# A change to a kernel

A Trainium2 kernel in raw Bass. Each change is traced through the code before it is run; then its result is given, and at the end why.

## The inputs

From the reference program:

~~~python
kernel_name = 'mk_gnn_resnorm_d4_gnn_r8_13d2c7'
~~~

The reference program's inputs, by name, type and shape:

~~~text
x: float32 [6250, 48]
src: int32 [206250]
dst: int32 [206250]
edge_attr_40: float32 [206250, 40]
edge_type_8: int32 [206250]
edge_weight: float32 [206250]
edge_weight1: float32 [206250, 1]
node_type_119: int32 [6250]
node_vec: float32 [6250]
L0_gnn_weights: float32 [16, 48, 48]
L0_gnn_bias: float32 [48]
L1_gnn_W1: float32 [48, 40]
L1_gnn_b1: float32 [48]
L1_gnn_W2: float32 [48, 48]
L1_gnn_b2: float32 [48]
L1_gnn_emb: float32 [119, 32]
L1_gnn_adaptW: float32 [32, 32]
L1_gnn_gamma: float32 [48]
L1_gnn_beta: float32 [48]
L2_gnn_weight1: float32 [8, 48, 48]
L2_gnn_weight2: float32 [8, 48, 48]
L2_gnn_bias1: float32 [48]
L2_gnn_bias2: float32 [48]
L3_gnn_W: float32 [48, 48]
L3_gnn_b: float32 [48]
~~~

## The kernel

This version passes the check below. Parts that the changes do not touch are left out, as marked.

~~~python
import concourse.bass as bass
from concourse import mybir
from concourse.alu_op_type import AluOpType as ALU
from contextlib import ExitStack, contextmanager
F32 = mybir.dt.float32
BF16 = mybir.dt.bfloat16
FP8 = mybir.dt.float8e4
I32 = mybir.dt.int32
U8 = mybir.dt.uint8
U32 = mybir.dt.uint32
ACT = mybir.ActivationFunctionType
AX = mybir.AxisListType
P = 128
N = 6250
D = 48
# ... lines 16 to 18 left out
G = 4
NG = 404
T = G * NG
K = 16
R = 40
Z, EM = 119, 32
# ... lines 25 to 28 left out
NGS = 452
AHEAD = 4
R1 = R + 3
TWO = R1 + R
# ... lines 33 to 36 left out
MW = D + 1
# ... lines 38 to 45 left out
    def sem(name):
        held.append(nc.alloc_semaphore(name=f"{label}_{name}"))
        return held[-1]
# ... lines 49 to 52 left out
def wait_alone(eng, semaphore, value, passed):
    eng.wait_ge(semaphore, value)
    eng.sem_inc(passed, 1)
class CountingSort:
    def __init__(self, nc, sb, memory, name, sem, key, shared, place, block_of, first_of):
        self.nc, self.key, self.place, self.block_of, self.first_of = nc, key, place, block_of, first_of
# ... lines 59 to 125 left out
def gnn_kernel(nc, h, out):
# ... lines 127 to 138 left out
    with ctx:
        def keep_sem(name):
            return ctx.enter_context(nc.semaphore(name))
        def sb(name, shape, dt, c=ctx):
            return c.enter_context(nc.sbuf_tensor(name, shape, dt))
        passed_sp, passed_act, passed_dve, passed_pe, passed_pool = passed = [
            keep_sem(f"passed_{e}") for e in ("sp", "act", "dve", "pe", "pool")]
# ... lines 146 to 148 left out
        cutoff = sb("cutoff", [P, T], F32)
        place = [sb(f"place{n}", [P, T], I32) for n in (1, 2)]
        block_of = [sb(f"block_of{n}", [P, NGS + AHEAD], I32) for n in (1, 2)]
        first_of = [sb(f"first_of{n}", [P, NGS + AHEAD], F32) for n in (1, 2)]
# ... lines 153 to 156 left out
        before = sb("before", [P, G, G * P], F32)
        ones_w = sb("ones_w", [P, G * P], F32)
        eye = sb("eye", [P, P], F32)
# ... lines 160 to 166 left out
        with stage(nc, "clear") as (sem, c1):
# ... lines 168 to 173 left out
            s_zero, s_fill, s_clear, s_ones, s_eye0 = (
# ... lines 175 to 383 left out
        with stage(nc, "cast") as (sem, c3):
# ... lines 385 to 398 left out
            s_cast, s_sum, s_deg = sem("s_cast"), sem("s_sum"), sem("s_deg")
# ... lines 400 to 487 left out
def in_order(eng, done):
    count = [0]
    def step(instruction):
        count[0] += 1
        instruction.then_inc(done, 1)
        eng.wait_ge(done, count[0])
# ... lines 494 to 509 left out
def layer0(nc, h, sb, strips8, strip32, many, cheb, x_sb, outdeg, eye, passed, keys, cutoff, place,
           edges2, sorted1):
    passed_sp, passed_act, passed_dve, passed_pe, passed_pool = passed
    U = 7
    W3 = 3 * D
    with stage(nc, "cheb") as (sem, c4):
# ... lines 516 to 526 left out
        acc = [c4.enter_context(nc.psum_tensor(f"acc{u}", [P, 512], F32)) for u in range(U)]
# ... lines 528 to 540 left out
        with nc.Block() as block:
            @block.sync
            def _(sp):
                def load_wide(n0, j, first):
                    if not first:
                        wait_alone(sp, s_strip, n0 + j, passed_sp)
                    sp.dma_start(wide, strip32(j)).then_inc(s_wide, 16)
                def load(n0, rr, u, first):
                    if not first:
                        wait_alone(sp, s_strip, n0 + rr * U + u - U + 1, passed_sp)
                    sp.dma_start(cbuf[:, u, :].bitcast(U8), strips8[bass.ds(rr * U + u, 1), :, :].rearrange("o p c -> p (o c)")
                                 ).then_inc(s_c[u], 16)
                def keep(k, slot):
                    wait_alone(sp, s_term, NB * (k + 1), passed_sp)
# ... lines 555 to 588 left out
            def _(pe):
                def strip(slot, n_div, n, u):
                    pe.wait_ge(s_c[u], 16 * (n_div + 1))
                    wait_alone(pe, s_accfree, n + 1, passed_pe)
                    for s in range(NB):
                        mm = nc.tensor.matmul(acc[u][:, 0:W3], cbuf[:, u, s * P:(s + 1) * P],
                                              parts[:, slot, s, :], start=(s == 0), stop=(s == NB - 1))
                    mm.then_inc(s_strip, 1)
                def wide_strip(slot, n, u):
# ... lines 598 to 600 left out
                    for s in range(NB):
                        mm = nc.tensor.matmul(acc[u][:, 0:D], wide[:, s * P:(s + 1) * P], scaled[:, slot, s, :],
                                              start=(s == 0), stop=(s == NB - 1))
                    mm.then_inc(s_strip, 1)
# ... lines 605 to 624 left out
            def _(act):
# ... lines 626 to 628 left out
                def pack1(i, s, b, first):
# ... lines 630 to 634 left out
                    nc.scalar.activation(row[:, b, :], place[0][:, cols], ACT.Copy).then_inc(s_packed, 1)
                    act.dma_start(record[:, b, :, 0:R], h["attr"][:, cols, :]).then_inc(s_attr[b], 16)
# ... lines 637 to 657 left out
            def _(dve):
                step = in_order(dve, s_prep4)
                step(nc.vector.tensor_scalar(dis[:, :], outdeg[:, :], 1e-12, None, ALU.max))
                dve.sem_inc(s_root_in, 1)
# ... lines 662 to 665 left out
                step(nc.vector.tensor_scalar(dis_m1[:, :], dis[:, :], -1.0, None, ALU.mult))
                step(nc.vector.tensor_scalar(dis_m2[:, :], dis[:, :], -2.0, None, ALU.mult))
# ... lines 668 to 670 left out
                dve.sem_inc(s_accfree, U)
                def split(slot, b, u, n):
# ... lines 673 to 677 left out
                    nc.vector.tensor_scalar(v, blk(term), dis[:, bass.ds(b, 1)], None, ALU.mult).then_inc(s_v, 1)
# ... lines 679 to 681 left out
                    nc.vector.tensor_tensor(r[:, u, :], v, hi, ALU.subtract).then_inc(s_r, 1)
# ... lines 683 to 685 left out
                    nc.vector.tensor_tensor(lo, r[:, u, :], mid, ALU.subtract).then_inc(s_parts, 1)
                def block_of_term(k, rr, u, slot, scale):
# ... lines 688 to 690 left out
                    nc.vector.tensor_reduce(y[:, u, :], acc[u][:, 0:W3].rearrange("p (s f) -> p f s", f=D),
                                            AX.X, ALU.add).then_inc(s_y, 1)
                    dve.wait_ge(s_y, n + 1)
                    dve.sem_inc(s_accfree, 1)
                    t = term[:, slot, bass.ds(b, 1), :].rearrange("p o f -> p (o f)")
                    nc.vector.scalar_tensor_tensor(t, y[:, u, :], scale[:, bass.ds(b, 1)], t,
                                                   ALU.mult, ALU.subtract).then_inc(s_term, 1)
                    split(slot, b, u, n + NB)
                dve.sem_inc(s_term, NB)
                with dve.Fori(0, NB // U) as rr:
                    for u in range(U):
                        split(0, rr * U + u, u, rr * U + u)
                with dve.Fori(0, NB // U) as rr:
                    for u in range(U):
                        block_of_term(1, rr, u, 1, dis_m1)
                with dve.Fori(0, (K - 2) // 2) as m:
                    for odd in range(2):
                        wait_alone(dve, s_kept[odd], (m + 1) * 16, passed_dve)
                        with dve.Fori(0, NB // U) as rr:
                            for u in range(U):
                                block_of_term(m * 2 + 2 + odd, rr, u, odd, dis_m2)
    U = 4
    Q = K // 2
    with stage(nc, "out0") as (sem, c5):
# ... lines 715 to 721 left out
        turned = [[c5.enter_context(nc.psum_tensor(f"turned{a}{b}", [P, 512], F32)) for b in range(2)] for a in range(2)]
        acc = [c5.enter_context(nc.psum_tensor(f"acc5_{u}", [P, 512], F32)) for u in range(2)]
        s_t = [sem(f"s_t{u}") for u in range(U)]
        s_w0 = sem("s_w0")
        s_turn, s_copyA, s_copyB, s_out0, s_ofree, s_tfree = (
            sem("s_turn"), sem("s_copyA"), sem("s_copyB"), sem("s_out0"), sem("s_ofree"), sem("s_tfree"))
        s_ln0, s_sq0, s_sqi0 = sem("s_ln0"), sem("s_sq0"), sem("s_sqi0")
        def over_blocks(eng, body):
            with eng.Fori(0, NB // U) as i:
# ... lines 731 to 733 left out
        with nc.Block() as block:
            @block.sync
            def _(sp):
                sp.dma_start(w0[:, :, :], h["w0"]).then_inc(s_w0, 16)
                sp.dma_start(b0[:, :], h["b0"]).then_inc(s_w0, 16)
                sp.sem_inc(s_tfree, U)
                def load(i, b, u):
                    wait_alone(sp, s_tfree, b + 1, passed_sp)
# ... lines 742 to 745 left out
            def _(pe):
                pe.wait_ge(s_w0, 32)
                def body(i, b, u):
                    o = u % 2
                    pe.wait_ge(s_t[u], 16 * (i + 1))
                    for a in range(2):
                        for q in range(Q // 2):
                            tr = nc.tensor.transpose(turned[o][a][0:2 * D, q * P:(q + 1) * P],
                                                     tin[:, u, 2 * (a * Q // 2 + q):2 * (a * Q // 2 + q) + 2, :]
                                                     .rearrange("p k f -> p (k f)"), eye[:, :])
                        tr.then_inc(s_turn, 1)
                    pe.wait_ge(s_copyA, b + 1)
                    pe.wait_ge(s_copyB, b + 1)
                    pe.sem_inc(s_tfree, 1)
                    pe.wait_ge(s_ofree, b + 1)
                    for q in range(Q):
                        mm = nc.tensor.matmul(acc[o][:, 0:D], tT[:, o, q, :], w0[:, q, :], start=(q == 0), stop=(q == Q - 1))
                    mm.then_inc(s_out0, 1)
                over_blocks(pe, body)
            @block.scalar
            def _(act):
                def body(i, b, u):
                    act.wait_ge(s_turn, b * 2 + 1)
                    act.wait_ge(s_out0, b + 1)
                    nc.scalar.activation(tT[:, u % 2, 0:Q // 2, :].rearrange("p q c -> p (q c)"),
                                         turned[u % 2][0][0:2 * D, :], ACT.Copy).then_inc(s_copyA, 1)
                act.sem_inc(s_out0, 2)
# ... lines 773 to 776 left out
            def _(dve):
                dve.sem_inc(s_ofree, 2)
                def body(i, b, u):
                    dve.wait_ge(s_turn, b * 2 + 2)
                    dve.wait_ge(s_out0, b + 1)
                    nc.vector.tensor_copy(tT[:, u % 2, Q // 2:Q, :].rearrange("p q c -> p (q c)"),
                                          turned[u % 2][1][0:2 * D, :]).then_inc(s_copyB, 1)
                    dve.wait_ge(s_out0, b + 3)
                    nc.vector.tensor_tensor(o_sb[:, bass.ds(b, 1), :].rearrange("p o f -> p (o f)"),
                                            acc[u % 2][:, 0:D], b0[:, :], ALU.add).then_inc(s_ofree, 1)
# ... lines 787 to 790 left out
                step(nc.vector.scalar_tensor_tensor(x_sb[:, :, :], o_sb[:, :, :], 0.0, x_sb[:, :, :], ALU.max, ALU.add))
                def root(var):
                    dve.sem_inc(s_sqi0, 1)
                    dve.wait_ge(s_sq0, 1)
                normalize(nc, step, root, x_sb[:, :, :], sq[:, :, :], col, None)
def tables_of_layer1(nc, h, sb, z_table, u_table, x_sb, e_parts):
    with stage(nc, "tables") as (sem, c6):
        emb = sb("emb", [Z, 2 * EM], F32, c6)
        embT = sb("embT", [EM, Z], F32, c6)
        adapt = sb("adapt", [EM, EM], F32, c6)
        kind = sb("kind", [P, NB], I32, c6)
        mult = sb("mult", [P, NB], F32, c6)
        of_node = sb("of_node", [P, NB, 2 * EM], F32, c6)
        u_rows = sb("u_rows", [P, NB, UW], F32, c6)
        adapted = c6.enter_context(nc.psum_tensor("adapted", [P, 512], F32))
# ... lines 806 to 809 left out
        with nc.Block() as block:
            @block.sync
            def _(sp):
                sp.dma_start(emb[:, 0:EM], h["emb"]).then_inc(s_small, 16)
# ... lines 814 to 816 left out
                sp.dma_start(mult[:, :], h["mult"]).then_inc(s_kind, 16)
# ... lines 818 to 820 left out
                sp.wait_ge(s_node, 16 * NB)
                sp.wait_ge(s_rows6, 3)
                sp.dma_start(u_table.rearrange("(b p) f -> p b f", p=P), u_rows[:, :, :]).then_inc(s_tab6, 16)
                sp.wait_ge(s_tab6, 16)
            @block.tensor
            def _(pe):
                pe.wait_ge(s_small, 48)
                nc.tensor.matmul(adapted[0:Z, 0:EM], embT[:, :], adapt[:, :], start=True, stop=True).then_inc(s_adapted, 1)
            @block.gpsimd
            def _(pool):
                pool.wait_ge(s_ztab, 16)
                pool.wait_ge(s_kind, 32)
                for b in range(NB):
                    pool.indirect_dma_start(out=of_node[:, b, :], out_offset=None, in_=z_table,
                                            in_offset=bass.IndirectOffsetOnAxis(ap=kind[:, b:b + 1].bitcast(U32), axis=0)
                                            ).then_inc(s_node, 16)
            @block.vector
            def _(dve):
                dve.wait_ge(s_adapted, 1)
                nc.vector.tensor_copy(emb[:, EM:2 * EM], adapted[0:Z, 0:EM]).then_inc(s_emb, 1)
                dve.wait_ge(s_kind, 32)
                nc.vector.tensor_tensor(u_rows[:, :, 0:D], x_sb[:, :, :], wide_ap(mult[:, :]), ALU.mult).then_inc(s_rows6, 1)
                nc.vector.tensor_copy(u_rows[:, :, D:D + 1].rearrange("p b o -> p (b o)"), mult[:, :]).then_inc(s_rows6, 1)
                dve.wait_ge(s_node, 16 * NB)
                nc.vector.tensor_copy(u_rows[:, :, D + 1:UW], of_node[:, :, EM:2 * EM]).then_inc(s_rows6, 1)
                step = in_order(dve, s_chain6)
                rest = of_node[:, :, 0:EM]
                for n in range(3):
                    part = e_parts[:, :, n * EM:(n + 1) * EM]
                    step(nc.vector.tensor_copy(part, rest))
                    if n < 2:
                        step(nc.vector.tensor_tensor(rest, rest, part, ALU.subtract))
def gather_rows(pool, table, ring, got, g, slot, ring_slot, s_got):
    for j in range(G):
        pool.indirect_dma_start(
            out=got[:, slot, j, :], out_offset=None, in_=table,
            in_offset=bass.IndirectOffsetOnAxis(ap=ring[:, ring_slot, j:j + 1].bitcast(U32), axis=0)
        ).then_inc(s_got[slot], 16)
def layer1_edges(nc, h, sb, sorted1, table, e_parts, block_of, first_of, eye, agg, passed):
    passed_sp, passed_act, passed_dve, passed_pe, passed_pool = passed
    U = 4
    with stage(nc, "edges1") as (sem, c7):
        rec = sb("rec", [P, U, G, R1], F32, c7)
# ... lines 864 to 890 stand in the diff
        s_silu = sem("s_silu")
        s_gatep = sem("s_gatep")
        s_e = sem("s_e")
        s_prod = sem("s_prod")
# ... lines 895 to 905 stand in the diff
            return i + (u + n) // U, (u + n) % U
        with nc.Block() as block:
            @block.sync
            def _(sp):
                sp.dma_start(w1[:, :], h["l1_w1"]).then_inc(s_const, 16)
                sp.dma_start(w2[:, :], h["l1_w2"]).then_inc(s_const, 16)
                sp.dma_start(b1[:, :], h["l1_b1"]).then_inc(s_const, 16)
                def load(g, u):
                    sp.dma_start(rec[:, u, :, :].rearrange("p j f -> p (j f)"),
                                 sorted1[bass.ds(g * SLOTS, SLOTS), :].rearrange("(p j) f -> p (j f)", p=P)
                                 ).then_inc(s_rec[u], 16)
# ... lines 917 to 923 stand in the diff
                    sp.wait_ge(s_rec[u], 16 * (NGS // U + 1))
            @block.gpsimd
            def _(pool):
                pool.iota(lanes[:, :], pattern=[[1, P]], base=0, channel_multiplier=0,
                          allow_small_or_imprecise_dtypes=True).then_inc(s_lanes, 1)
                def body(i, g, u):
                    wait_alone(pool, s_ring, g + 1, passed_pool)
                    wait_alone(pool, s_used, g + 1, passed_pool)
                    gather_rows(pool, table, ring, got, g, u, u, s_got)
                loop(pool, body)
# ... lines 934 to 1067 stand in the diff
    with stage(nc, "edges2") as (sem, c9):
        rec = sb("rec9", [P, U, G, R2], F32, c9)
        onehot = sb("onehot9", [P, U, G, P], F32, c9)
        ring = sb("ring9", [P, U, G], I32, c9)
        rel = sb("rel9", [P, U, G], F32, c9)
        lanes = sb("lanes9", [P, P], F32, c9)
        got = sb("got9", [P, U, G, D], F32, c9)
        sum_p = [c9.enter_context(nc.psum_tensor(f"sum9_{n}", [P, 512], F32)) for n in range(2)]
        s_rec = [sem(f"s_rec9_{u}") for u in range(U)]
        s_got = [sem(f"s_got9_{u}") for u in range(U)]
        s_ring, s_rel, s_onehot = sem("s_ring9"), sem("s_rel9"), sem("s_onehot9")
        s_sum = sem("s_sum9")
        s_acc = sem("s_acc9")
        s_lanes, s_agg0 = sem("s_lanes9"), sem("s_agg0_9")
        def loop(eng, body):
            with eng.Fori(0, NGS // U) as i:
                for u in range(U):
                    body(i, i * U + u, u)
        with nc.Block() as block:
            @block.sync
            def _(sp):
                def load(g, u):
                    sp.dma_start(rec[:, u, :, :].rearrange("p j f -> p (j f)"),
                                 sorted2[bass.ds(g * SLOTS, SLOTS), :].rearrange("(p j) f -> p (j f)", p=P)
                                 ).then_inc(s_rec[u], 16)
                for u in range(U):
                    load(u, u)
                def body(i, g, u):
                    wait_alone(sp, s_onehot, g + 1, passed_sp)
                    load(g + U, u)
                loop(sp, body)
                for u in range(U):
                    sp.wait_ge(s_rec[u], 16 * (NGS // U + 1))
            @block.gpsimd
            def _(pool):
                pool.iota(lanes[:, :], pattern=[[1, P]], base=0, channel_multiplier=0,
                          allow_small_or_imprecise_dtypes=True).then_inc(s_lanes, 1)
                def body(i, g, u):
                    wait_alone(pool, s_ring, g + 1, passed_pool)
                    wait_alone(pool, s_sum, g + 1, passed_pool)
                    gather_rows(pool, table, ring, got, g, u, u, s_got)
                loop(pool, body)
            @block.tensor
            def _(pe):
                def body(i, g, u):
                    pe.wait_ge(s_onehot, g + 1)
                    pe.wait_ge(s_got[u], 16 * G * (i + 1))
                    pe.wait_ge(s_acc, g + 1)
                    for j in range(G):
                        mm = nc.tensor.matmul(sum_p[u % 2][:, 0:D], onehot[:, u, j, :], got[:, u, j, :],
                                              start=(j == 0), stop=(j == G - 1))
                    mm.then_inc(s_sum, 1)
                loop(pe, body)
            @block.vector
            def _(dve):
                dve.sem_inc(s_sum, U)
                dve.sem_inc(s_acc, 2)
# ... lines 1125 to 1127 left out
                def prepare(i, g, u):
                    dve.wait_ge(s_rec[u], 16 * (i + 1))
                    dve.wait_ge(s_sum, g + 1)
                    nc.vector.tensor_copy(ring[:, u, :], rec[:, u, :, 0:1].rearrange("p j o -> p (j o)")).then_inc(s_ring, 1)
                    nc.vector.tensor_scalar(rel[:, u, :], rec[:, u, :, 2:3].rearrange("p j o -> p (j o)"),
                                            first_of[:, bass.ds(g, 1)], None, ALU.subtract).then_inc(s_rel, 1)
                    dve.wait_ge(s_rel, g + 1)
                    for j in range(G):
                        one = nc.vector.tensor_scalar(onehot[:, u, j, :], lanes[:, :], rel[:, u, j:j + 1],
                                                      rec[:, u, j, 1:2], ALU.is_equal, ALU.mult)
                    one.then_inc(s_onehot, 1)
                for g in range(3):
                    prepare(0, g, g)
                def body(i, g, u):
                    prepare(i + (u + 3) // U, g + 3, (u + 3) % U)
                    blk = dve.value_load(block_of[0:1, bass.ds(g, 1)], min_val=0, max_val=NB - 1)
                    at = agg[:, bass.ds(blk, 1), :].rearrange("p o f -> p (o f)")
                    dve.wait_ge(s_sum, g + U + 1)
                    nc.vector.tensor_tensor(at, at, sum_p[u % 2][:, 0:D], ALU.add).then_inc(s_acc, 1)
                    dve.wait_ge(s_acc, g + 3)
                loop(dve, body)
def end_of_layer1(nc, h, sb, agg, x_sb):
    with stage(nc, "end1") as (sem, c8):
# ... lines 1151 to 1157 left out
        with nc.Block() as block:
# ... lines 1159 to 1168 left out
            def _(dve):
# ... lines 1170 to 1172 left out
                def root(var):
                    roots[0] += 1
                    dve.sem_inc(s_rti8, 1)
                    dve.wait_ge(s_rt8, roots[0])
                step(nc.vector.tensor_scalar(tot[:, :], agg[:, :, D:MW].rearrange("p b o -> p (b o)"), 1e-8, None, ALU.max))
                step(nc.vector.reciprocal(tot[:, :], tot[:, :]))
                step(nc.vector.tensor_tensor(y[:, :, :], agg[:, :, 0:D], wide_ap(tot[:, :]), ALU.mult))
                step(nc.vector.tensor_tensor(y[:, :, :], y[:, :, :], x_sb[:, :, :], ALU.add))
                normalize(nc, step, root, y[:, :, :], sq[:, :, :], col, None)
                step(nc.vector.tensor_tensor(y[:, :, :], y[:, :, :], row_ap(gamma[:, :]), ALU.mult))
                step(nc.vector.tensor_tensor(y[:, :, :], y[:, :, :], row_ap(beta[:, :]), ALU.add))
                step(nc.vector.tensor_tensor(x_sb[:, :, :], y[:, :, :], x_sb[:, :, :], ALU.add))
                normalize(nc, step, root, x_sb[:, :, :], sq[:, :, :], col, None)
def table_of_layer2(nc, h, sb, r_table, x_sb, eye, passed_pe):
    Q = NR // 2
    C = 4
    with stage(nc, "rtable") as (sem, c9):
# ... lines 1190 to 1193 left out
        w1 = sb("w1_9", [D, Q, 2 * D], F32, c9)
        w2 = sb("w2_9", [2 * D, Q, 2 * D], F32, c9)
        b1 = sb("b1_9", [2 * D, 1], F32, c9)
        turned = c9.enter_context(nc.psum_tensor("turned9", [P, 512], F32))
        hp = [c9.enter_context(nc.psum_tensor(f"hp9_{q}", [P, 512], F32)) for q in range(2)]
        rp = [c9.enter_context(nc.psum_tensor(f"rp9_{c}", [P, 512], F32)) for c in range(C)]
# ... lines 1200 to 1202 left out
        def chunks(eng, body):
            with eng.Fori(0, NB // C) as i:
                body(i, i * C, C)
            body(NB // C, NB - 1, 1)
        with nc.Block() as block:
            @block.sync
            def _(sp):
                sp.dma_start(w1[:, :, :], h["l2_w1"]).then_inc(s_c9, 16)
                sp.dma_start(w2[:, :, :], h["l2_w2"]).then_inc(s_c9, 16)
                sp.dma_start(b1[:, :], h["l2_b1"]).then_inc(s_c9, 16)
                def body(i, b0, n):
                    sp.wait_ge(s_rows9, i + 1)
                    sp.sem_inc(s_c9, 1)
                    dst = r_table.rearrange("(b p r) f -> p b (r f)", p=P, r=NR)[:, bass.ds(b0, n), :]
                    sp.dma_start(dst, rows[:, 0:n, :]).then_inc(s_stored, 16)
# ... lines 1218 to 1220 left out
            def _(pe):
                pe.wait_ge(s_c9, 48)
                def body(i, b0, n):
                    wait_alone(pe, s_xc, i + 1, passed_pe)
                    for c in range(n):
                        tr = nc.tensor.transpose(turned[0:D, c * P:(c + 1) * P], xc[:, c, :], eye[:, :])
                    tr.then_inc(s_turn9, 1)
                    pe.wait_ge(s_xT, i + 1)
                    for q in range(Q):
                        pe.wait_ge(s_hT, i * Q + q + 1)
                        nc.tensor.matmul(hp[q % 2][0:2 * D, 0:n * P], w1[:, q, :], xT[:, 0:n * P],
                                         start=True, stop=True).then_inc(s_hp, 1)
                    pe.wait_ge(s_hT, (i + 1) * Q + 2)
                    for c in range(n):
                        for q in range(Q):
                            mm = nc.tensor.matmul(rp[c][:, q * 2 * D:(q + 1) * 2 * D], hT[:, q, c * P:(c + 1) * P],
                                                  w2[:, q, :], start=True, stop=True)
                    mm.then_inc(s_rp, 1)
                chunks(pe, body)
            @block.scalar
            def _(act):
                act.sem_inc(s_hT, 2)
                act.wait_ge(s_c9, 48)
                def body(i, b0, n):
                    for q in range(Q):
                        act.wait_ge(s_hp, i * Q + q + 1)
                        nc.scalar.activation(hT[:, q, 0:n * P], hp[q % 2][0:2 * D, 0:n * P], ACT.Relu,
                                             bias=b1[:, :]).then_inc(s_hT, 1)
                chunks(act, body)
            @block.vector
            def _(dve):
                dve.sem_inc(s_stored, 16)
                def body(i, b0, n):
                    nc.vector.tensor_copy(xc[:, 0:n, :], x_sb[:, bass.ds(b0, n), :]).then_inc(s_xc, 1)
                    dve.wait_ge(s_turn9, i + 1)
                    nc.vector.tensor_copy(xT[:, 0:n * P], turned[0:D, 0:n * P]).then_inc(s_xT, 1)
                    dve.wait_ge(s_rp, i + 1)
                    dve.wait_ge(s_stored, 16 * (i + 1))
                    for c in range(n):
                        cpy = nc.vector.tensor_copy(rows[:, c, :], rp[c][:, 0:NR * D])
                    cpy.then_inc(s_rows9, 1)
                chunks(dve, body)
def end_of_layer2(nc, h, sb, agg, x_sb):
    with stage(nc, "end2") as (sem, c8):
        bias = sb("bias10", [P, D], F32, c8)
# ... lines 1266 to 1268 left out
        with nc.Block() as block:
            @block.sync
            def _(sp):
                sp.dma_start(bias[:, :], h["l2_b2"]).then_inc(s_in10, 16)
# ... lines 1273 to 1277 left out
            def _(dve):
                step = in_order(dve, s_chain10)
                dve.wait_ge(s_in10, 16)
                def root(var):
                    dve.sem_inc(s_rti10, 1)
# ... lines 1283 to 1287 left out
def layer3(nc, h, sb, strips8, strip32, many, x_sb, outdeg, eye, passed):
    U = 7
    W3 = 3 * D
    passed_sp, passed_act, passed_dve, passed_pe, passed_pool = passed
    with stage(nc, "layer3") as (sem, c11):
# ... lines 1293 to 1304 left out
        acc = [c11.enter_context(nc.psum_tensor(f"acc11_{u}", [P, 512], F32)) for u in range(U)]
        s_c = [sem(f"s_c11_{u}") for u in range(U)]
        s_strip, s_accfree, s_chain, s_parts, s_sum, s_deg = (
            sem("s_strip11"), sem("s_accfree11"), sem("s_chain11"), sem("s_parts11"), sem("s_sum11"), sem("s_deg11"))
        s_rt, s_rti = sem("s_rt11"), sem("s_rti11")
        with nc.Block() as block:
            @block.sync
            def _(sp):
                def load(rr, u, first):
                    if not first:
                        wait_alone(sp, s_strip, rr * U + u - U + 1, passed_sp)
# ... lines 1316 to 1323 left out
                with sp.Else():
                    sp.dma_start(wide, strip32(0)).then_inc(s_wide, 16)
                    with sp.Fori(1, NB) as j:
                        wait_alone(sp, s_strip, j, passed_sp)
                        sp.dma_start(wide, strip32(j)).then_inc(s_wide, 16)
            @block.tensor
            def _(pe):
                def strip(rr, u):
                    wait_alone(pe, s_c[u], 16 * (rr + 1), passed_pe)
                    wait_alone(pe, s_accfree, rr * U + u + 1, passed_pe)
                    for s in range(NB):
                        mm = nc.tensor.matmul(acc[u][:, 0:W3 + 1], cbuf[:, u, s * P:(s + 1) * P], parts[:, s, :],
                                              start=(s == 0), stop=(s == NB - 1))
                    mm.then_inc(s_strip, 1)
                def wide_strip(rr, u):
# ... lines 1339 to 1344 left out
                    for s in range(NB):
                        mm = nc.tensor.matmul(acc[u][:, 0:D], wide[:, s * P:(s + 1) * P], v[:, s, :],
                                              start=(s == 0), stop=(s == NB - 1))
                    mm.then_inc(s_strip, 1)
# ... lines 1349 to 1364 left out
            def _(dve):
                step = in_order(dve, s_chain)
                step(nc.vector.tensor_scalar(ci[:, :], outdeg[:, :], 1.0, None, ALU.max))
                dve.sem_inc(s_rti, 1)
# ... lines 1369 to 1378 left out
                dve.sem_inc(s_parts, 1)
                dve.sem_inc(s_accfree, U)
                with dve.Fori(0, NB // U) as rr:
                    for u in range(U):
                        n = rr * U + u
                        dve.wait_ge(s_strip, n + 1)
                        nc.vector.tensor_reduce(agg[:, bass.ds(n, 1), :].rearrange("p o f -> p (o f)"),
                                                acc[u][:, 0:W3].rearrange("p (s f) -> p f s", f=D),
                                                AX.X, ALU.add).then_inc(s_sum, 1)
                        nc.vector.tensor_copy(deg[:, bass.ds(n, 1)], acc[u][:, W3:W3 + 1]).then_inc(s_deg, 1)
                        dve.wait_ge(s_sum, n + 1)
                        dve.wait_ge(s_deg, n + 1)
                        dve.sem_inc(s_accfree, 1)
                step(nc.vector.tensor_scalar(cj[:, :], deg[:, :], 1.0, None, ALU.max))
                dve.sem_inc(s_rti, 1)
# ... lines 1394 to 1414 left out
        with nc.Block() as block:
# ... lines 1416 to 1420 left out
            def _(pe):
                pe.wait_ge(s_w, 32)
                def body(b, u):
                    wait_alone(pe, s_hc, b + 1, passed_pe)
                    nc.tensor.transpose(acc[u][0:D, 0:P], hc[:, u, :], eye[:, :]).then_inc(s_tn, 1)
                    pe.wait_ge(s_hT, b + 1)
                    nc.tensor.matmul(acc[2 + u][:, 0:D], hT[:, u, :], wt[:, :], start=True, stop=True).then_inc(s_mm, 1)
                blocks(pe, body)
            @block.scalar
            def _(act):
                def body(b, u):
                    act.wait_ge(s_tn, b + 1)
                    nc.scalar.activation(hT[:, u, :], acc[u][0:D, 0:P], ACT.Copy).then_inc(s_hT, 1)
# ... lines 1434 to 1439 left out
                def body(b, u):
                    nc.vector.tensor_copy(hc[:, u, :], agg[:, bass.ds(b, 1), :].rearrange("p o f -> p (o f)")).then_inc(s_hc, 1)
                    dve.wait_ge(s_mm, b + 1)
                    nc.vector.tensor_tensor(v[:, bass.ds(b, 1), :].rearrange("p o f -> p (o f)"), acc[2 + u][:, 0:D],
                                            b3[:, :], ALU.add).then_inc(s_o, 1)
# ... lines 1445 to 1547 left out
~~~

## The check

Each version is built for the chip and then run in the instruction-level simulator with its race detector on. The run must end, and the outputs must be finite and agree with the reference within bounds. A version can fail by a data race, a semaphore race, a deadlock, NaN or inf, wrong values, a read of memory that it has not written, or a refusal by the build. The simulator fills memory that was never written with NaN and refuses most reads of bytes that still belong to an earlier tile.

## Change 1, to the kernel above

~~~diff
--- before.py
+++ after.py
@@ -864,27 +864,35 @@
         onehot = sb("onehot", [P, U, G, P], F32, c7)
         ring = sb("ring", [P, U, G], I32, c7)
         rel = sb("rel", [P, U, G], F32, c7)
+        cutoff = sb("cutoff_of_group", [P, U, G], F32, c7)
         lanes = sb("lanes", [P, P], F32, c7)
         got = sb("got", [P, U, G, UW], F32, c7)
         msg = sb("msg", [P, 2, G, MW], F32, c7)
-        prod = sb("prod", [P, G, 3 * EM], F32, c7)
-        logit = sb("logit", [P, G], F32, c7)
-        gate = sb("gate", [P, G, D], F32, c7)
-        attrT = sb("attrT", [TWO, G // 2 * P], F32, c7)
-        onehotT = sb("onehotT", [P, G * P], BF16, c7)
-        hid = sb("hid", [2 * D + 1, G // 2 * P], F32, c7)
+        prod = sb("prod", [P, 2, G, 3 * EM], F32, c7)
+        logit = sb("logit", [P, 2, G], F32, c7)
+        gate = sb("gate", [P, 2, G, D], F32, c7)
+        cut = sb("cut", [P, 2, G, D], F32, c7)
+        attrT = sb("attrT", [TWO, 2, G // 2 * P], F32, c7)
+        onehotT = sb("onehotT", [P, 2, G * P], BF16, c7)
+        hid = sb("hid", [2 * D + 1, 2, G // 2 * P], F32, c7)
         w1 = sb("w1_7", [TWO, 2 * D], F32, c7)
         w2 = sb("w2_7", [2 * D + 1, 2 * D], F32, c7)
         b1 = sb("b1_7", [2 * D, 1], F32, c7)
-        def bank(name):
-            return c7.enter_context(nc.psum_tensor(name, [P, 512], F32))
-        attr_p, hid_p, onehot_p, sum_p = bank("attr_p"), bank("hid_p"), bank("onehot_p"), bank("sum_p")
-        e_p = [bank("e_p0"), bank("e_p1")]
-        gate_p = [bank("gate_p0"), bank("gate_p1")]
+        def halves(name):
+            return c7.enter_context(nc.psum_tensor(name, [P, 2, 256], F32))
+        def banks(name):
+            return [c7.enter_context(nc.psum_tensor(f"{name}{n}", [P, 512], F32)) for n in range(2)]
+        attr_p, hid_p, gate_p, sum_p = (halves(n) for n in ("attr_p", "hid_p", "gate_p", "sum_p"))
+        onehot_p, e_p = banks("onehot_p"), banks("e_p")
         s_rec = [sem(f"s_rec{u}") for u in range(U)]
         s_got = [sem(f"s_got{u}") for u in range(U)]
         s_ring = sem("s_ring")
+        s_cutoff = sem("s_cutoff")
+        s_rel = sem("s_rel")
+        s_onehot = sem("s_onehot")
         s_used = sem("s_used")
+        s_turn = sem("s_turn")
+        s_turned = sem("s_turned")
         s_attrT = sem("s_attrT")
         s_onehotT = sem("s_onehotT")
         s_hidden = sem("s_hidden")
@@ -895,11 +903,10 @@
         s_gadd = sem("s_gadd")
         s_sum = sem("s_sum")
         s_acc = sem("s_acc")
-        s_turn, s_turned, s_onehot, s_rel, s_logit, s_gcw, s_mult = (
-            sem("s_turn"), sem("s_turned"), sem("s_onehot"), sem("s_rel"), sem("s_logit"), sem("s_gcw"), sem("s_mult"))
+        s_logit, s_cut, s_mult = sem("s_logit"), sem("s_cut"), sem("s_mult")
         s_const, s_ones, s_lanes, s_agg0 = sem("s_const7"), sem("s_ones7"), sem("s_lanes7"), sem("s_agg0")
-        def loop(eng, body):
-            with eng.Fori(0, NGS // U) as i:
+        def loop(eng, body, start=0):
+            with eng.Fori(start, NGS // U) as i:
                 for u in range(U):
                     body(i, i * U + u, u)
         def ahead(i, u, n):
@@ -917,7 +924,8 @@
                 for u in range(U):
                     load(u, u)
                 def body(i, g, u):
-                    wait_alone(sp, s_used, g + U + 1, passed_sp)
+                    for s in (s_turn, s_ring, s_cutoff, s_rel):
+                        wait_alone(sp, s, g + 1, passed_sp)
                     load(g + U, u)
                 loop(sp, body)
                 for u in range(U):
@@ -934,134 +942,168 @@
             @block.tensor
             def _(pe):
                 pe.wait_ge(s_const, 48)
-                def turn(i, g, u):
+                def turn_attributes(i, g, u):
                     wait_alone(pe, s_rec[u], 16 * (i + 1), passed_pe)
                     wait_alone(pe, s_attrT, g + 1, passed_pe)
                     for q in range(2):
                         tr = nc.tensor.transpose(
-                            attr_p[0:TWO, q * P:(q + 1) * P],
+                            attr_p[0:TWO, u % 2, q * P:(q + 1) * P],
                             rec[:, u, 2 * q:2 * q + 2, :].rearrange("p t f -> p (t f)")[:, 0:TWO], eye[:, :])
                     tr.then_inc(s_turn, 1)
+                def turn_ones(g, u):
                     pe.wait_ge(s_onehot, g + 1)
                     pe.wait_ge(s_onehotT, g + 1)
                     for j in range(G):
-                        tr = nc.tensor.transpose(onehot_p[:, j * P:(j + 1) * P], onehot[:, u, j, :], eye[:, :])
+                        tr = nc.tensor.transpose(onehot_p[u % 2][:, j * P:(j + 1) * P], onehot[:, u, j, :], eye[:, :])
                     tr.then_inc(s_turned, 1)
-                def hidden(g):
-                    pe.wait_ge(s_attrT, g + 2)
+                def hidden(g, u):
+                    pe.wait_ge(s_attrT, g + 3)
                     pe.wait_ge(s_silu, g + 1)
-                    nc.tensor.matmul(hid_p[0:2 * D, 0:2 * P], w1[:, :], attrT[:, :], start=True, stop=True
+                    nc.tensor.matmul(hid_p[0:2 * D, u % 2, :], w1[:, :], attrT[:, u % 2, :], start=True, stop=True
                                      ).then_inc(s_hidden, 1)
                 def fetch(g, u):
                     blk = pe.value_load(block_of[0:1, bass.ds(g, 1)], min_val=0, max_val=NB - 1)
-                    pe.wait_ge(s_onehotT, g + 2)
+                    pe.wait_ge(s_onehotT, g + 3)
                     pe.wait_ge(s_prod, g + 1)
                     for j in range(G):
-                        mm = nc.tensor.matmul(e_p[u % 2][:, j * 3 * EM:(j + 1) * 3 * EM], onehotT[:, j * P:(j + 1) * P],
+                        mm = nc.tensor.matmul(e_p[u % 2][:, j * 3 * EM:(j + 1) * 3 * EM],
+                                              onehotT[:, u % 2, j * P:(j + 1) * P],
                                               e_parts[:, bass.ds(blk, 1), :].rearrange("p o f -> p (o f)"),
                                               start=True, stop=True)
                     mm.then_inc(s_e, 1)
                 def gates(g, u):
-                    pe.wait_ge(s_silu, g + 2)
+                    pe.wait_ge(s_silu, g + 3)
                     pe.wait_ge(s_gadd, g + 1)
                     for q in range(2):
-                        mm = nc.tensor.matmul(gate_p[u % 2][:, q * 2 * D:(q + 1) * 2 * D], hid[:, q * P:(q + 1) * P],
-                                              w2[:, :], start=True, stop=True)
+                        mm = nc.tensor.matmul(gate_p[:, u % 2, q * 2 * D:(q + 1) * 2 * D],
+                                              hid[:, u % 2, q * P:(q + 1) * P], w2[:, :], start=True, stop=True)
                     mm.then_inc(s_gatep, 1)
-                for g in range(2):
-                    turn(0, g, g)
-                    hidden(g)
-                    fetch(g, g)
-                    gates(g, g)
+                for g in range(3):
+                    turn_attributes(0, g, g)
+                    if g > 0:
+                        hidden(g - 1, g - 1)
+                        fetch(g - 1, g - 1)
+                    if g > 1:
+                        gates(g - 2, g - 2)
+                    turn_ones(g, g)
                 def body(i, g, u):
+                    i3, u3 = ahead(i, u, 3)
+                    turn_attributes(i3, g + 3, u3)
+                    hidden(g + 2, (u + 2) % U)
+                    fetch(g + 2, (u + 2) % U)
+                    gates(g + 1, (u + 1) % U)
+                    turn_ones(g + 3, u3)
                     pe.wait_ge(s_used, g + U + 1)
                     pe.wait_ge(s_acc, g + 1)
                     for j in range(G):
-                        mm = nc.tensor.matmul(sum_p[:, 0:MW], onehot[:, u, j, :], msg[:, u % 2, j, :],
+                        mm = nc.tensor.matmul(sum_p[:, u % 2, 0:MW], onehot[:, u, j, :], msg[:, u % 2, j, :],
                                               start=(j == 0), stop=(j == G - 1))
                     mm.then_inc(s_sum, 1)
-                    i2, u2 = ahead(i, u, 2)
-                    turn(i2, g + 2, u2)
-                    hidden(g + 2)
-                    fetch(g + 2, u2)
-                    gates(g + 2, u2)
                 loop(pe, body)
             @block.scalar
             def _(act):
                 act.wait_ge(s_const, 48)
-                act.sem_inc(s_attrT, 1)
-                act.sem_inc(s_onehotT, 1)
-                act.sem_inc(s_silu, 1)
-                def body(g):
+                for s in (s_attrT, s_onehotT, s_silu):
+                    act.sem_inc(s, 2)
+                def copy_attributes(g, u):
                     act.wait_ge(s_turn, g + 1)
                     act.wait_ge(s_hidden, g + 1)
-                    nc.scalar.activation(attrT[:, :], attr_p[0:TWO, 0:2 * P], ACT.Copy).then_inc(s_attrT, 1)
+                    nc.scalar.activation(attrT[:, u % 2, :], attr_p[0:TWO, u % 2, :], ACT.Copy).then_inc(s_attrT, 1)
+                def silu(g, u):
+                    act.wait_ge(s_hidden, g + 3)
+                    act.wait_ge(s_gatep, g + 1)
+                    nc.scalar.activation(hid[0:2 * D, u % 2, :], hid_p[0:2 * D, u % 2, :], ACT.Silu, bias=b1[:, :]
+                                         ).then_inc(s_silu, 1)
+                def copy_ones(g, u):
                     act.wait_ge(s_turned, g + 1)
                     act.wait_ge(s_e, g + 1)
-                    nc.scalar.activation(onehotT[:, :], onehot_p[:, :], ACT.Copy).then_inc(s_onehotT, 1)
-                    act.wait_ge(s_hidden, g + 2)
-                    act.wait_ge(s_gatep, g + 1)
-                    nc.scalar.activation(hid[0:2 * D, :], hid_p[0:2 * D, 0:2 * P], ACT.Silu, bias=b1[:, :]
-                                         ).then_inc(s_silu, 1)
+                    nc.scalar.activation(onehotT[:, u % 2, :], onehot_p[u % 2][:, :], ACT.Copy).then_inc(s_onehotT, 1)
                 act.wait_ge(s_ones, 1)
-                for g in range(2):
-                    body(g)
-                loop(act, lambda i, g, u: body(g + 2))
+                for g in range(3):
+                    copy_attributes(g, g)
+                    if g > 0:
+                        silu(g - 1, g - 1)
+                    copy_ones(g, g)
+                def body(i, g, u):
+                    copy_attributes(g + 3, (u + 3) % U)
+                    silu(g + 2, (u + 2) % U)
+                    copy_ones(g + 3, (u + 3) % U)
+                loop(act, body)
             @block.vector
             def _(dve):
-                for s, n in ((s_used, U), (s_hidden, 1), (s_gatep, 1), (s_e, 1), (s_prod, 2), (s_gadd, 2),
-                             (s_sum, U), (s_acc, 1)):
+                for s, n in ((s_used, U), (s_hidden, 2), (s_gatep, 2), (s_e, 2), (s_prod, 2), (s_gadd, 2),
+                             (s_sum, U), (s_acc, 2)):
                     dve.sem_inc(s, n)
                 nc.vector.memset(agg[:, :, :], 0.0).then_inc(s_agg0, 1)
-                nc.vector.memset(hid[2 * D:2 * D + 1, :], 1.0).then_inc(s_ones, 1)
+                nc.vector.memset(hid[2 * D:2 * D + 1, :, :], 1.0).then_inc(s_ones, 1)
                 dve.wait_ge(s_lanes, 1)
                 dve.wait_ge(s_agg0, 1)
+                def field(u, f):
+                    return rec[:, u, :, f:f + 1].rearrange("p j o -> p (j o)")
                 def prepare(i, g, u):
                     dve.wait_ge(s_rec[u], 16 * (i + 1))
-                    nc.vector.tensor_copy(ring[:, u, :], rec[:, u, :, R + 1:R + 2].rearrange("p j o -> p (j o)")
-                                          ).then_inc(s_ring, 1)
+                    nc.vector.tensor_copy(ring[:, u, :], field(u, R + 1)).then_inc(s_ring, 1)
+                    nc.vector.tensor_copy(cutoff[:, u, :], field(u, R)).then_inc(s_cutoff, 1)
+                    nc.vector.tensor_scalar(rel[:, u, :], field(u, R + 2), first_of[:, bass.ds(g, 1)], None,
+                                            ALU.subtract).then_inc(s_rel, 1)
+                def ones_of(g, u):
                     dve.wait_ge(s_sum, g + 1)
-                    nc.vector.tensor_scalar(rel[:, u, :], rec[:, u, :, R + 2:R1].rearrange("p j o -> p (j o)"),
-                                            first_of[:, bass.ds(g, 1)], None, ALU.subtract).then_inc(s_rel, 1)
                     dve.wait_ge(s_rel, g + 1)
                     for j in range(G):
                         one = nc.vector.tensor_scalar(onehot[:, u, j, :], lanes[:, :], rel[:, u, j:j + 1], None, ALU.is_equal)
                     one.then_inc(s_onehot, 1)
-                def messages(i, g, u):
+                def products(i, g, u):
                     b = u % 2
                     dve.wait_ge(s_got[u], 16 * G * (i + 1))
-                    dve.wait_ge(s_e, g + 2)
+                    dve.wait_ge(s_e, g + 3)
                     nc.vector.tensor_tensor(
-                        prod[:, :, :].rearrange("p j (n k) -> p j n k", n=3),
+                        prod[:, b, :, :].rearrange("p j (n k) -> p j n k", n=3),
                         e_p[b][:, 0:G * 3 * EM].rearrange("p (j n k) -> p j n k", j=G, n=3),
                         got[:, u, :, D + 1:UW].unsqueeze(2).to_broadcast([P, G, 3, EM]), ALU.mult).then_inc(s_prod, 1)
+                    dve.wait_ge(s_cutoff, g + 1)
+                    nc.vector.tensor_tensor(cut[:, b, :, :], got[:, u, :, 0:D],
+                                            cutoff[:, u, :].unsqueeze(2).to_broadcast([P, G, D]), ALU.mult).then_inc(s_cut, 1)
                     dve.wait_ge(s_sum, g + 3)
                     nc.vector.tensor_copy(msg[:, b, :, D:MW], got[:, u, :, D:MW]).then_inc(s_mult, 1)
+                def sum_products(g, u):
                     dve.wait_ge(s_prod, g + 3)
-                    nc.vector.tensor_reduce(logit[:, :], prod[:, :, :], AX.X, ALU.add).then_inc(s_logit, 1)
+                    nc.vector.tensor_reduce(logit[:, u % 2, :], prod[:, u % 2, :, :], AX.X, ALU.add).then_inc(s_logit, 1)
+                def add_logits(g, u):
+                    b = u % 2
                     dve.wait_ge(s_logit, g + 1)
-                    dve.wait_ge(s_gatep, g + 2)
-                    nc.vector.tensor_tensor(gate[:, :, :], gate_p[b][:, 0:G * D].rearrange("p (j f) -> p j f", j=G),
-                                            logit[:, :].unsqueeze(2).to_broadcast([P, G, D]), ALU.add).then_inc(s_gadd, 1)
+                    dve.wait_ge(s_gatep, g + 3)
+                    nc.vector.tensor_tensor(gate[:, b, :, :], gate_p[:, b, 0:G * D].rearrange("p (j f) -> p j f", j=G),
+                                            logit[:, b, :].unsqueeze(2).to_broadcast([P, G, D]), ALU.add).then_inc(s_gadd, 1)
+                def messages(g, u):
+                    b = u % 2
                     dve.wait_ge(s_gadd, g + 3)
-                    nc.vector.tensor_tensor(gate[:, :, :], gate[:, :, :], rec[:, u, :, R:R + 1].to_broadcast([P, G, D]),
-                                            ALU.mult).then_inc(s_gcw, 1)
-                    dve.wait_ge(s_gcw, g + 1)
+                    dve.wait_ge(s_cut, g + 1)
                     dve.wait_ge(s_mult, g + 1)
-                    nc.vector.tensor_tensor(msg[:, b, :, 0:D], gate[:, :, :], got[:, u, :, 0:D], ALU.mult
+                    nc.vector.tensor_tensor(msg[:, b, :, 0:D], gate[:, b, :, :], cut[:, b, :, :], ALU.mult
                                             ).then_inc(s_used, 1)
-                for g in range(2):
-                    prepare(0, g, g)
-                def body(i, g, u):
-                    messages(i, g, u)
-                    i2, u2 = ahead(i, u, 2)
-                    prepare(i2, g + 2, u2)
+                def add_sum(g, u):
                     blk = dve.value_load(block_of[0:1, bass.ds(g, 1)], min_val=0, max_val=NB - 1)
                     at = agg[:, bass.ds(blk, 1), :].rearrange("p o f -> p (o f)")
                     dve.wait_ge(s_sum, g + U + 1)
-                    nc.vector.tensor_tensor(at, at, sum_p[:, 0:MW], ALU.add).then_inc(s_acc, 1)
                     dve.wait_ge(s_acc, g + 2)
-                loop(dve, body)
+                    nc.vector.tensor_tensor(at, at, sum_p[:, u % 2, 0:MW], ALU.add).then_inc(s_acc, 1)
+                for g in range(3):
+                    prepare(0, g, g)
+                    ones_of(g, g)
+                def body(i, g, u, first=False):
+                    i3, u3 = ahead(i, u, 3)
+                    products(i, g, u)
+                    prepare(i3, g + 3, u3)
+                    sum_products(g, u)
+                    if not first:
+                        add_sum(g - 1, u + 1)
+                    add_logits(g, u)
+                    ones_of(g + 3, u3)
+                    messages(g, u)
+                for u in range(U):
+                    body(0, u, u, u == 0)
+                loop(dve, body, 1)
+                add_sum(NGS - 1, U - 1)
 def layer2_edges(nc, h, sb, sorted2, table, block_of, first_of, agg, passed):
     passed_sp, passed_act, passed_dve, passed_pe, passed_pool = passed
     U = 4
~~~

### Trace

1. Hunks in order.
- Buffers: adds `cutoff_of_group`, `cut`, and a second half for `prod`, `logit`, `gate`, `attrT`, `onehotT` and `hid`.
- PSUM: `attr_p`, `hid_p`, `gate_p` and `sum_p` become `[P, 2, 256]` F32. `onehot_p` and `e_p` are lists of two `[P, 512]` tensors.
- Semaphores: adds `s_cutoff` and `s_cut`, drops `s_gcw`. `loop` gains `start`.
- SP: `load(g + U, u)` waits on `s_turn`, `s_ring`, `s_cutoff` and `s_rel` at `g + 1`.
- PE: `turn` splits in two and runs three groups ahead; `hidden` and `fetch` run two ahead, `gates` one.
- ACT: split into `copy_attributes`, `silu` and `copy_ones`.
- DVE: split into stages, with `add_sum` one group late and four peeled bodies.

2. Space and shapes. A half is 256*4 = 1024 bytes, so each `halves` tensor is 2048 bytes, one bank. Four such tensors plus 2+2 full ones make 8 banks, which fits. Attribute and hidden widths are 2*128 = 256, gates 4*48 = 192, sums 49. SBUF growth is about 7 KiB; the total cannot be formed because other allocations are left out.

3. Is `rec` overwritten early? Its readers for group g are the attribute transposes (`s_turn`), the ring copy (`s_ring`), the cutoff copy (`s_cutoff`) and the subtract (`s_rel`). SP waits for all four at `g + 1`. The multiply that used to read `rec` now reads `cutoff`. Closed by that loop of waits.

4. Are the slots of `ring`, `cutoff` and `rel` safe when `prepare(g + 3)` rewrites those of g-1? The gather of g-1 finished before `products(g-1)` passed `s_got[u]`. The cutoff reader finished before `messages(g-1)` passed `s_cut >= g`. For `rel`, `products(g-1)` waited `s_e >= g + 2`, so `fetch(g-1)` finished; that followed `copy_ones(g-1)`, `turn_ones(g-1)` and its `s_onehot >= g`. Closed. The new read of `cutoff` has `dve.wait_ge(s_cutoff, g + 1)`.

5. DVE pairs. `prod[b]` of g-2 was read by a reduction whose `s_logit` was awaited. `logit[b]` was read by an add covered by `s_gadd >= g + 1` in `messages(g-2)`. `cut[b]` and `gate[b]` of g-2 are covered by `s_sum >= g + 3` in `ones_of(g + 2)`, since that sum needed `s_used`. The `msg[b]` rewrite waits `s_sum >= g + 3`, meaning sums 0..g-2. `got[u]` is released by `s_used >= g + 1`, after `s_cut`, `s_mult` and the gate chain. No byte race appears here.

6. First trips. PE g=0 needs `s_attrT >= 1` (initially 2), then `s_onehot >= 1` and `s_onehotT >= 1`. At g=1, `hidden(0)` needs `s_attrT >= 3`, the copy of group 0; `fetch(0)` needs `s_onehotT >= 3` and `s_prod >= 1`. At g=2, `gates(0)` needs `s_silu >= 3`. ACT meets these in the order copy 0, ones 0, copy 1, silu 0, ones 1. DVE prologue waits `s_sum >= 1, 2, 3` against an initial 4. No cycle.

7. Middle trip, g=8. PE turns attributes 11, hidden 10, fetch 10 (needs products 8), gates 9 (needs add 7), turns ones 11 (needs `ones_of(11)`), then sum 8 (needs messages 8). DVE does products 8 (fetch 8, done in PE trip 6), prepare 11, add_sum 7, add_logits 8 (gates 8, PE trip 7), ones 11, messages 8. Each need lies earlier in its producer's order.

8. Last trip, g=451. Preparation reaches 454, within 452+4 columns of `first_of`; fetch reads `block_of` at 453. SP loads through 455, and its final waits expect 16*114. `add_sum(NGS - 1, U - 1)` picks half 3 % 2 = 1, matching group 451. In the loop, `add_sum(g - 1, u + 1)` has the same parity as u-1. `s_acc >= g + 2` against the initial 2 means adds 0..g-1 landed, so repeated blocks in `agg` are ordered.

9. Does packing disturb accumulation? Only `sum_p` accumulates over several matmuls; its four run consecutively on PE, so no other `start=True` in that bank interrupts them. Clearing flags does not clear the other half's data. The value arithmetic `gate * (cutoff * got)` is the former product in another order, finite for finite inputs.

10. Can two engines meet in the bank of `hid_p`? PE executes `hidden(g + 2, ...)` after `pe.wait_ge(s_attrT, g + 5)`, with g+2 inserted, and `s_silu >= g + 3`. The latter counts silu 0..g only. ACT, after `copy_attributes(g + 2)`, runs `silu(g + 1)`, whose waits are `s_hidden >= g + 4` and `s_gatep >= g + 2`. For g=8: PE hidden 10 waits for copy 10 and silu 8. ACT silu 9 follows copy 10 and needs only hidden 9 and gates 7. Thus the end of copy 10 can release hidden 10 and silu 9 together. PE writes `hid_p[..., 0, :]`, ACT reads `hid_p[..., 1, :]`. The bytes differ, but both halves lie in the same 2 KiB bank and the same partitions 0..95. Nothing orders the pair.

11. By the Trainium skill's page "PSUM — Partial Sum Buffer", two engines in one bank and quadrant at once collide even at disjoint columns, and guarding must be by bank and quadrant rather than by address. The half-based counters guard bytes only.

12. The other packed banks. `gates(9)` waits for add 7, while DVE add_logits 8 reads the other half of `gate_p`: also unordered. `turn_attributes(11)` waits for copy 9, while copy 10 may be reading `attr_p`: PE's preceding waits reach ones copy 9 and silu 8, neither of which follows copy 10. For `sum_p`, sum 8 waits messages 8, which DVE issues after add_sum 7, and the Trainium skill calls the VectorE queue strict FIFO; this pair is much less exposed. `onehot_p` and `e_p` use separate banks per parity and their counters suffice.

13. Could the prologue already meet it? `hidden(1)` needs `s_attrT >= 4`, copy 1, and `s_silu >= 2`, met by the initial count. ACT then runs `silu(0)` right after copy 1. The pair hidden 1 against silu 0 is open on the first trips, before any output exists.

14. Weighing. Counts, slots and byte-level reuse close, and no deadlock or wrong value was found. The leading fault is the unordered PE write and ACT read in the one bank of `hid_p`, then `gate_p` and `attr_p`. The remaining uncertainty is whether the check judges these by bank or only by bytes; it names bank conflicts among data races. The forecast is a data race in the form of a PSUM bank conflict, first at `hidden(1)` against `silu(0)`.

Verdict before the run: it fails with a data race (chance of passing: 42 in 100).

### Result

The version failed with a data race.

~~~text
PsumBankConflict: PSUM bank conflict (core 0): PE WRITE(attr_p) and the earlier Activation READ(attr_p) both use PSUM bank 0, partitions 0-31, and nothing orders them: the earlier instruction is Activation instruction #4356 and engine PE is only synchronized with Activation instructions through #4355.
Prior Instruction I-7978 : ACT Activation wait:S[edges1_s_hidden]>=1 out=[dt.float32@attrT_set:[[512, 83], [1, 256]]] in=[dt.float32@attr_p_set:[[512, 83], [1, 256]], 0, 1, 0] func=ActivationFunctionType.Copy  update:S[edges1_s_attrT]++1
Current Instruction I-7664 :  PE Matmult out=[dt.float32@attr_p_set+256:[[512, 83], [1, 128]]] in=[dt.float32@eye_set:[[128, 128], [1, 128]], dt.float32@rec_set+172:[[688, 128], [1, 83]]] start_tensor_calc=True stop_tensor_calc=True is_transpose=True tile_size=(128, 128) tile_position=(0, 0) 
~~~

## Trying a fix

Step 12 found this `attr_p` fault. `eye_set`, `rec_set+172` (slot 1, 4*43) and `attr_p_set+256` mark `turn_attributes(1)`; `s_hidden>=1` marks `copy_attributes(0)`, #4356. PE needs `s_attrT >= 2`, already initial. All four packed banks need writes counted after the preceding group's read.

~~~diff
--- before.py
+++ after.py
@@ -945,5 +945,5 @@
                 def turn_attributes(i, g, u):
                     wait_alone(pe, s_rec[u], 16 * (i + 1), passed_pe)
-                    wait_alone(pe, s_attrT, g + 1, passed_pe)
+                    wait_alone(pe, s_attrT, g + 2, passed_pe)
                     for q in range(2):
                         tr = nc.tensor.transpose(
@@ -959,5 +959,5 @@
                 def hidden(g, u):
                     pe.wait_ge(s_attrT, g + 3)
-                    pe.wait_ge(s_silu, g + 1)
+                    pe.wait_ge(s_silu, g + 2)
                     nc.tensor.matmul(hid_p[0:2 * D, u % 2, :], w1[:, :], attrT[:, u % 2, :], start=True, stop=True
                                      ).then_inc(s_hidden, 1)
@@ -974,5 +974,5 @@
                 def gates(g, u):
                     pe.wait_ge(s_silu, g + 3)
-                    pe.wait_ge(s_gadd, g + 1)
+                    pe.wait_ge(s_gadd, g + 2)
                     for q in range(2):
                         mm = nc.tensor.matmul(gate_p[:, u % 2, q * 2 * D:(q + 1) * 2 * D],
@@ -995,5 +995,5 @@
                     turn_ones(g + 3, u3)
                     pe.wait_ge(s_used, g + U + 1)
-                    pe.wait_ge(s_acc, g + 1)
+                    pe.wait_ge(s_acc, g + 2)
                     for j in range(G):
                         mm = nc.tensor.matmul(sum_p[:, u % 2, 0:MW], onehot[:, u, j, :], msg[:, u % 2, j, :],
~~~

With two initial counts, each changed wait now includes the read of group n-1 before PE writes group n, while the reader of n already waits for that write. In the loop, PE waits for copy g+2, silu g+1, add g and add_sum g-1; each needs only earlier PE work, so no cycle appears. Group 0 passes on the initial counts and no space is added. The remaining risk is a second race hidden by the first. Chance of passing: 88 in 100.

The patched version passed the check.

The run confirms that the four raised waits satisfy the check, with no deadlock; it was not run on a chip. They cure the fault and give up overlap between one half's write and the other's read. "All four packed banks need" is too wide: `sum_p` was already ordered, since sum g waits for `messages(g)`, issued after `add_sum(g - 1)` on the same in-order queue. No run tested a hunk alone.

## Why change 1 failed

The deciding rule, in the message and on the Trainium skill's page "PSUM — Partial Sum Buffer", is that different engines must be ordered per bank and quadrant, even at disjoint columns. Before the change, one `attr_p` buffer and a seed of 1 made the wait at g + 1 require copies 0..g-1. By that page, overlap on a chip raises `PSUM_COLLISION`, and colliding reads mostly return wrong data, so the missing order is a real hazard there.

The trace in hindsight. Step 12 names the reported `attr_p` pair in a middle trip; steps 10 and 11 decided the forecast through the sister pair on `hid_p`.
Step 14 is false in "first at `hidden(1)` against `silu(0)`": the reported pair is transpose 1 against copy 0, and PE issues transpose 1 one prologue pass before `hidden(1)`, ahead of `hidden(0)` too. Its words "it names bank conflicts among data races" are also false: the printed check names a data race and says nothing of banks.
The result settles that the checker judges by bank. The `hid_p` and `gate_p` pairs are open by the code but were not reported. The patched version closes both, by `s_silu` and `s_gadd` at g + 2.

To carry over. When a PSUM tensor is split into halves of one bank and its free-slot semaphore is seeded with 2, check each engine's access to one half against every other engine's access to the other half in the same 32-partition quadrant, starting with the first trips that the seed alone lets through.
